# Post-norm transformer block with quantised projections, rotary attention and an MLP

A Trainium2 kernel in raw Bass, and a series of changes to it. Each change is traced through the code, then its result is given.

The kernel quantises 4096 rows of `x`, projects them, applies rotary tables, and stores split keys and queries to DRAM; these setup steps are listed in `BEFORE` and `SETUP_AT`. The first attention pass, which runs the `SETUP_AT` steps between its units, walks 32 blocks of 32 units: PE computes scores into PSUM, ACT takes exponentials into the `PB` ring, PE sums them against `V17` in `ACC`, and DVE saves each block. Some late units share their exponentials between ACT and a polynomial on DVE. Meanwhile Pool loads the MLP weights in 44 pieces and DVE checks that each survives a bf16 round trip; a flag then selects the exact or the general MLP, and another repeats attention with row maxima if the sums left their range. Explicit semaphores order all engines and transfers.

## The inputs

The reference program's inputs, by name, type and shape:

~~~text
L0_attn_x: float32 [1, 4096, 256]
L0_attn_Wqkv_w: float32 [256, 256]
L0_attn_Wqkv_b: float32 [256]
L0_attn_U: float32 [16, 32]
L0_attn_Wo_w: float32 [256, 256]
L0_ffn_w1_w: float32 [1024, 256]
L0_ffn_w1_s: float32 [1024]
L0_ffn_w2_w: float32 [1024, 256]
L0_ffn_w2_s: float32 [1024]
L0_ffn_h1_w: float32 [1024, 1024]
L0_ffn_h1_s: float32 [1024]
L0_ffn_h2_w: float32 [1024, 1024]
L0_ffn_h2_s: float32 [1024]
L0_ffn_w3_w: float32 [256, 1024]
L0_ffn_w3_s: float32 [256]
~~~

## The kernel

This version passes the check below. Parts that the changes do not touch are left out, as marked.

~~~python
import itertools
from contextlib import ExitStack
import numpy as np
import concourse.bass as bass
from concourse import mybir
F32, F32R, BF16, I32 = mybir.dt.float32, mybir.dt.float32r, mybir.dt.bfloat16, mybir.dt.int32
ALU = mybir.AluOpType
ACT = mybir.ActivationFunctionType
AX = mybir.AxisListType
P = 128
N, D, H = 4096, 256, 16
DK = D // H
HALF = DK // 2
NT = N // P
QW = 512
NQ = N // QW
TQ = QW // P
HT = NT // H
KT = N // P
DC = D // P
HID = 1024
HC = HID // P
VW = 32
BL = 4
NBLK = H // BL
KQ = 8
KEYS = KQ * P
QPB = KT // KQ
PAIRS = 2 * KT
NB_ALL = NQ * NBLK
SLOTS = 3
RING = 6
ROUND = 1.5 * 2.0 ** 23
EPS = 1e-5
YS = 2
XB, FB = 3, 4
WCHUNKS = (2 * DC * HID + 2 * HC * HID + HC * D) // QW
SUM_LOW, SUM_HIGH = 1e-26, 1e37
SHIFT = 0.04
WPIECES = [2 * DC * HID // QW, HC * HID // QW, HC * HID // QW, HC * D // QW]
XT, PR, KT_, KG, KN, KM, QT_, QN = "XT", "PR", "KT", "KG", "KN", "KM", "QT", "QN"
BEFORE = [(XT, 0, 0), (PR, 0, 0), (PR, 1, 0), (KT_, 0, 0), (KT_, 1, 0), (XT, 0, 1), (KG, 0, 0), (KG, 1, 0),
          (QT_, 0, 0), (QT_, 1, 0), (PR, 0, 1), (PR, 1, 1), (KN, 0, 0), (QN, 0, 0), (KT_, 0, 1), (KT_, 1, 1),
          (KG, 0, 1), (KG, 1, 1), (KN, 0, 1), (KM, 0, 1), (XT, 0, 2), (PR, 0, 2), (PR, 1, 2)]
SETUP_AT = {}
# ... lines 46 to 56 left out
AFTER = {(PR, 1, 0): [("keys", 0), ("quantise", 1), ("queries", 0)], (QN, 0, 0): [("quantise", 2)], (KM, 0, NQ - 1): [("queries", 1)]}
# ... lines 58 to 63 left out
USE = {_v: _k for _k, _v in enumerate(BEFORE + [SETUP_AT[_u] for _u in sorted(SETUP_AT)])}
assert len(USE) == len(BEFORE) + len(SETUP_AT)
LATE_AT = {1: ((0, 1), (2, 1), (11, 3)), 11: ((5, 1), (9, 1), (19, 1)), 14: ((12, 3), (17, 1), (26, 0)),
           25: ((22, 1), (24, 0), (30, 3))}
LATE_BLOCKS = range(7, NB_ALL - 1)
LATE = [KT * _b + _u for _b in LATE_BLOCKS for _u in LATE_AT]
LATE_NUMBER = {_u: _k for _k, _u in enumerate(LATE)}
PLACES = {}
for _b in LATE_BLOCKS:
    for _u, _at in LATE_AT.items():
        for _what, (_v, _place) in zip((0, 1, "sums"), _at):
            PLACES.setdefault((KT * _b + _v, _place), []).append((_what, KT * _b + _u))
ACT_PAIRS = [(_u, _s) for _u in range(NB_ALL * KT) for _s in range(1 if _u in LATE_NUMBER else 2)]
IN_UNIT = {}
for _p, (_u, _s) in enumerate(ACT_PAIRS):
    IN_UNIT.setdefault(_u, []).append(_p)
IN_RING = list(itertools.accumulate((int(_u not in LATE_NUMBER) for _u in range(NB_ALL * KT)), initial=0))
CHECK_UNITS = [_u for _u in range(166, 260) if _u % KT not in (0, 1, KT - 1)][:WCHUNKS]
POW2 = (1.0000001192092896, -0.6931469440460205, 0.24022120237350464, -0.05550713092088699, 0.009675541892647743,
        -0.001327647129073739)
LOG2E = 1.4426950408889634
TO_WHOLE = ROUND + 127.0
KEYS_AT, CONSTS_AT = {1: 24, 2: 56, 3: 88}, {1: 27, 2: 59, 3: 91}
class Steps:
    def __init__(self, eng, sem, base=0):
        self.eng, self.sem, self.base, self.n = eng, sem, base, 0
    def did(self, ins):
        ins.then_inc(self.sem, 1)
        self.n += 1
    def settle(self):
        self.eng.wait_ge(self.sem, self.base + self.n)
def postln_block(nc, a, out):
    ctx = ExitStack()
    with ctx:
        def sb(name, shape, dt):
            return ctx.enter_context(nc.sbuf_tensor(name, shape, dt))
        def sem(name):
            return ctx.enter_context(nc.semaphore(name))
        KSD = nc.dram_tensor("KSD", (H, 2 * DK + 1, N), F32).ap()
        QSD = nc.dram_tensor("QSD", (H, 2 * DK + 2, N), F32).ap()
# ... lines 104 to 120 left out
        def scope(*shapes):
            with ExitStack() as life:
                return [life.enter_context(nc.sbuf_tensor(*shape)) for shape in shapes]
        def weight_tiles(life, exact):
            dt, tag = (F32R, "r") if exact else (F32, "f")
            return [life.enter_context(nc.sbuf_tensor(name + tag, shape, dt)) for name, shape in (
                ("w12", [P, 2, DC, HID]), ("wh1", [P, HC, HID]), ("wh2", [P, HC, HID]), ("w3", [P, HC, D]))]
# ... lines 128 to 140 left out
        with ExitStack() as life:
            _, EXP = scope(("below_EXP", [P, (2 * DC + HC) * HID], F32), ("EXP", [P, 7, 2 * QW], F32))
# ... lines 143 to 160 left out
            ("TD", [P, 4 * QW], F32), ("TP", [P, 4 * QW], F32),
            ("xg", [P, 2, TQ, D], F32), ("xq", [P, TQ, D], F32), ("qb", [P, TQ, D], BF16),
            ("rq", [P, TQ, H, DK], F32), ("rk", [P, TQ, H, DK], F32), ("rkT", [P, 2, QW], F32),
            ("sqq", [P, 2, QW], F32R), ("sqk", [P, 2, QW], F32R),
            ("qhl", [P, 2, 2, QW], F32R), ("khl", [P, 2, 2, QW], F32R),
            ("sqr", [H, QW], F32R), ("kcr", [H, KEYS], F32R),
            ("rotq", [P, 2, NT, HALF], F32), ("rotk", [P, 2, HT * H * HALF], F32), ("bias", [P, D], F32),
            ("UTt", [2 * DK, P], F32), ("gblk", [P, P], F32), ("ones", [P, KEYS], F32),
            ("nbk", [P, 2, H], F32R), ("kmp", [H, 4 * H], F32))
        PS = ctx.enter_context(nc.psum_tensor("PS", [P, 8, QW], F32))
        ACC, MISC = PS[:, 6, :], PS[:, 7, :]
        MISCB = MISC.bitcast(BF16).rearrange("p (a b) -> p a b", b=P)
        W = TD[:, 0:1024].rearrange("p (w c d) -> p w c d", w=2, d=D)
        WA = TD[:, 1024:2048].rearrange("p (w c d) -> p w c d", w=2, d=D)
        WB = TP[:, 0:1024].rearrange("p (w c d) -> p w c d", w=2, d=D)
        WSG = TP[:, 1024:1536].bitcast(BF16).rearrange("p (w c d) -> p w c d", w=2, d=D)
        wc = [yq[:, :, :].rearrange("p i d -> p (i d)")[:, k * QW:(k + 1) * QW] for k in range(2)]
        wc16 = [qTb[:, 4 * k:4 * k + 4, :].rearrange("p a b -> p (a b)") for k in range(2)]
        consts_in, weights_in, x_in = sem("consts_in"), sem("weights_in"), [sem(f"x_in{k}") for k in range(2)]
        dve_set, pe_set = sem("dve_set"), sem("pe_set")
        dve_p, dve_c = sem("dve_p"), sem("dve_c")
        x_used, q_ready, proj_saved, qT_saved = sem("x_used"), sem("q_ready"), sem("proj_saved"), sem("qT_saved")
        rq_ready, rk_ready, rk_saved = sem("rq_ready"), sem("rk_ready"), sem("rk_saved")
        setup_full, setup_read = sem("setup_full"), sem("setup_read")
        q_high, k_high, q_abs, k_abs = sem("q_high"), sem("k_high"), sem("q_abs"), sem("k_abs")
        consts_ready, dve_s = sem("consts_ready"), sem("dve_s")
        q_out, k_out = [sem(f"q_out{g}") for g in range(NQ)], [sem(f"k_out{g}") for g in range(NQ)]
        qn_out, consts_out = [sem(f"qn_out{g}") for g in range(NQ)], [sem(f"consts_out{b}") for b in range(NBLK)]
        attended = sem("attended")
        y_back, x_back = sem("y_back"), sem("x_back")
        w_in = {e: [sem(f"w_in{k}_{e}") for k in range(4)] for e in (True, False)}
        w_count = {True: [1, 1, 16 * WPIECES[2], 1], False: [16] * 4}
        wc_in, dve_w, weights_checked = [sem(f"wc_in{k}") for k in range(2)], sem("dve_w"), sem("weights_checked")
        stored = sem("stored")
        poly_scores, poly_read, poly_ready, late_free, dve_e = (sem("poly_scores"), sem("poly_read"), sem("poly_ready"),
                                                                sem("late_free"), sem("dve_e"))
        def attempt(tag, rows):
            at = {name: sem(f"{name}_{tag}") for name in (
                "scores_ready", "probs_ready", "probs_free", "acc_saved", "y_ready", "dve_step")}
            for name in ("k_in", "q_in", "y_out"):
                at[name] = [sem(f"{name}{k}_{tag}") for k in range(2)]
            at["rows"] = rows
            return at
        def wait_alone(eng, *waits):
            waits = [(sem, value if isinstance(value, int) else eng.to_reg(value)) for sem, value in waits]
            eng.wait_ge(consts_in, 16)
            for sem, value in waits:
                eng.wait_ge(sem, value)
        first, again = attempt("first", 3 * DK + 1), attempt("again", 3 * DK + 2)
        sums_checked, sums_T, flag_ready = sem("sums_checked"), sem("sums_T"), sem("flag_ready")
# ... lines 211 to 233 left out
        K_DVE_F = {True: 50, False: 25}
# ... lines 235 to 252 left out
        def sums_pe(pe, at, unit, hb):
            kt = unit % KT
            c, u = divmod(kt, HT)
            for i in range(BL):
                h = hb * BL + i
                ins = pe.matmul(ACC[i * VW:i * VW + DK + 1, :], V17[:, HT * h + u, c, :],
                                PB[:, (2 * unit + i // 2) % RING, (i % 2) * QW:(i % 2 + 1) * QW],
                                start=kt == 0, stop=kt == KT - 1, tile_position=(0, i * VW))
            ins.then_inc(at["probs_free"], 1)
        def attend_pe(pe, at, n0, blocks, one):
            units = blocks * KT
# ... lines 264 to 274 left out
        def attend_act(act, at, n0, blocks, one):
            for pair in range(2 * blocks * KT):
                act.wait_ge(at["scores_ready"], n0 * PAIRS + (pair + 1 + one))
                if pair >= RING or one:
                    act.wait_ge(at["probs_free"], n0 * KT + (max(0, (pair - RING) // 2 + 1) + one))
                slot = 2 * (pair % SLOTS)
                act.activation(PB[:, pair % RING, :], PS[:, slot:slot + 2, :].rearrange("p a b -> p (a b)"),
                               ACT.Exp).then_inc(at["probs_ready"], 1)
        def attend_dve(v, at, n0, blocks, one):
            sums = accS[:, :].rearrange("p (b f) -> p b f", f=VW)
            for b in range(blocks):
                s = Steps(v, at["dve_step"], n0 * 2 + (2 * b + 2 * one))
                v.wait_ge(at["probs_free"], n0 * KT + (b * KT + KT + one))
                if b > 0 or one:
                    v.wait_ge(at["y_ready"], n0 + (b + one))
# ... lines 290 to 298 left out
        y_rows = a["y"].rearrange("(n r) (q c) -> n (r q) c", n=NB_ALL, c=H * DK)
        def load_keys(sp, at, q):
            hb, k = divmod(q % (NBLK * QPB), QPB)
            ks = KSD.rearrange("(s e) r k -> e r s k", e=2)
            for e in range(2):
                for r0, r1, to in ((0, 2 * DK, 0), (DK, 2 * DK, 2 * DK)):
                    sp.dma_start(KSL[64 * e + to:64 * e + to + r1 - r0, q % 2, :, :].bitcast(F32),
                                 ks[e, r0:r1, 2 * hb:2 * hb + 2, k * KEYS:(k + 1) * KEYS]).then_inc(at["k_in"][q % 2], 16)
        def load_consts(sp, at, q):
            hb = q // QPB % NBLK
            ks = KSD.rearrange("(s e) r k -> e r s k", e=2)
            for e in range(2):
                sp.dma_start(KSL[64 * e + 3 * DK:64 * e + 3 * DK + 1, q % 2, :, :].bitcast(F32),
                             ks[e, 2 * DK:2 * DK + 1, 2 * hb:2 * hb + 2, 0:KEYS]).then_inc(at["k_in"][q % 2], 16)
        def load_queries(sp, at, b, j):
            hb = b % NBLK
            qs = QSD.rearrange("(s e) r k -> e r s k", e=2)
            for e in range(2):
                for r0, r1, to in ((0, DK, 0), (0, at["rows"] - DK, DK)):
                    sp.dma_start(QSL[64 * e + to:64 * e + to + r1 - r0, b % 2, :, :].bitcast(F32),
                                 qs[e, r0:r1, 2 * hb:2 * hb + 2, bass.ds(j * QW, QW)]).then_inc(at["q_in"][b % 2], 16)
        def attend_sp(sp, at, n0, j0, blocks, one):
            def spill(b):
                sp_wait(at["y_ready"], n0 + (b + 1 + one))
                row = y_rows[bass.ds(n0 + b, 1)].rearrange("a p c -> (a p) c") if one else y_rows[b]
                sp.dma_start(row, Y[:, b % YS, :, :].rearrange("p h f -> p (h f)")).then_inc(at["y_out"][b % YS], 16)
# ... lines 325 to 343 left out
        BANKS = (7, 0, 1, 2, 3, 4, 5)
# ... lines 345 to 382 left out
        def setup_act(act, what, i, g):
            use = USE[what, i, g]
            bank = PS[:, bank_number[use], :]
            if use < len(BEFORE) and what in (XT, KT_, KG, QT_):
                act.wait_ge(setup_full, use + 1)
                if what == XT:
                    if g:
                        act.wait_ge(setup_full, USE[PR, 1, g - 1] + 1)
                    act.copy(qTb[:, :, :].rearrange("p a b -> p (a b)"), bank.bitcast(BF16)).then_inc(qT_saved, 1)
                elif what == KT_:
                    if g:
                        act.wait_ge(setup_full, USE[KG, i, g - 1] + 1)
                    act.copy(rkT[:, i, :], bank).then_inc(rk_saved, 1)
                else:
                    hl, high, out, count = (khl, k_high, k_out, 128) if what == KG else (qhl, q_high, q_out, 64)
                    if i == 0 and g:
                        act.wait_ge(out[g - 1], count)
                    act.copy(hl[:, 0, i, :], bank).then_inc(high, 1)
            if what == KG and i == 1:
                act.wait_ge(k_high, 2 * g + 2)
                if g:
                    act.wait_ge(setup_full, USE[KN, 0, g - 1] + 1)
                act.activation(sqk[:, :, :], khl[:, 0, :, :].bitcast(F32), ACT.Abs).then_inc(k_abs, 1)
            if what == QT_ and i == 1:
                act.wait_ge(q_high, 2 * g + 2)
                if g:
                    act.wait_ge(setup_full, USE[QN, 0, g - 1] + 1)
                act.activation(sqq[:, :, :], qhl[:, 0, :, :].bitcast(F32), ACT.Abs).then_inc(q_abs, 1)
# ... lines 411 to 425 left out
        def rotate_queries(v, s, g):
            t = [TD[:, k * QW:(k + 1) * QW].rearrange("p (i h f) -> p i h f", i=TQ, f=HALF) for k in range(4)]
            src = V17[:, g * TQ:(g + 1) * TQ, :, 0:DK]
            cos, sin = (rotq[:, k, g * TQ:(g + 1) * TQ, :].unsqueeze(2).to_broadcast([P, TQ, H, HALF]) for k in range(2))
            even, odd = src[:, :, :, 0:DK:2], src[:, :, :, 1:DK:2]
            if g:
                v.wait_ge(rq_ready, 2 * g)
            for k, (x, y) in enumerate(((even, cos), (odd, sin), (even, sin), (odd, cos))):
                s.did(v.tensor_tensor(t[k], x, y, ALU.mult))
            s.settle()
            if g:
                v.wait_ge(setup_full, USE[QT_, 1, g - 1] + 1)
            v.tensor_tensor(rq[:, :, :, 0:HALF], t[0], t[1], ALU.subtract).then_inc(rq_ready, 1)
            v.tensor_tensor(rq[:, :, :, HALF:DK], t[2], t[3], ALU.add).then_inc(rq_ready, 1)
        def keys_of(x):
            return x.rearrange("p i c f -> p (i c) f").rearrange("p (h k) f -> p h k f", h=TQ // HT)
        def rotate_keys(v, s, g):
            t = [TP[:, k * QW:(k + 1) * QW].rearrange("p (h k f) -> p h k f", h=TQ // HT, f=HALF) for k in range(4)]
            cos, sin = (rotk[:, k, :].rearrange("p (k f) -> p k f", f=HALF).unsqueeze(1).to_broadcast(
                [P, TQ // HT, HT * H, HALF]) for k in range(2))
            rkv = keys_of(rk[:, :, :, :])
            src = keys_of(V17[:, g * TQ:(g + 1) * TQ, :, 0:DK])
            even, odd = src[:, :, :, 0:DK:2], src[:, :, :, 1:DK:2]
            if g:
                v.wait_ge(rk_ready, 2 * g)
            for k, (x, y) in enumerate(((even, cos), (odd, sin), (even, sin), (odd, cos))):
                s.did(v.tensor_tensor(t[k], x, y, ALU.mult))
            s.settle()
            if g:
                v.wait_ge(setup_full, USE[KT_, 1, g - 1] + 1)
            v.tensor_tensor(rkv[:, :, :, 0:HALF], t[0], t[1], ALU.subtract).then_inc(rk_ready, 1)
            v.tensor_tensor(rkv[:, :, :, HALF:DK], t[2], t[3], ALU.add).then_inc(rk_ready, 1)
        def setup_dve(v, s, what, i, g):
# ... lines 459 to 461 left out
            if what == XT:
                if before:
                    v.wait_ge(qT_saved, g + 1)
                    v.nop().then_inc(setup_read, 1)
                else:
                    v.wait_ge(setup_full, use + 1)
# ... lines 468 to 470 left out
                    v.wait_ge(qT_saved, g + 1)
                    v.nop().then_inc(setup_read, 1)
            elif what == PR:
                m = mx[:, g % 2, :, :]
# ... lines 475 to 485 left out
            elif what == KT_:
                if before:
                    v.wait_ge(rk_saved, 2 * g + i + 1)
                    v.nop().then_inc(setup_read, 1)
                else:
                    v.wait_ge(setup_full, use + 1)
                    v.tensor_copy(rkT[:, i, :], bank).then_inc(rk_saved, 1)
                    v.wait_ge(rk_saved, 2 * g + i + 1)
                    v.nop().then_inc(setup_read, 1)
            elif what in (KG, QT_):
                hl, high, out, count = (khl, k_high, k_out, 128) if what == KG else (qhl, q_high, q_out, 64)
                v.wait_ge(setup_full, use + 1)
                if i == 0 and g:
                    v.wait_ge(out[g - 1], count)
                    v.wait_ge(k_abs if what == KG else q_abs, g)
                if not before:
                    v.tensor_copy(hl[:, 0, i, :], bank).then_inc(high, 1)
# ... lines 503 to 513 left out
            elif what == KM:
                v.wait_ge(setup_full, use + 1)
                v.tensor_reduce(kmp[:, H:H + 1], bank[0:H, 0:H], AX.X, ALU.max).then_inc(setup_read, 1)
                v.wait_ge(setup_read, use + 1)
                if g > 1:
                    v.wait_ge(consts_out[g // 2 - 1], 16)
                v.tensor_scalar(kcr[:, :], ones[0:H, :], kmp[:, H:H + 1], -SHIFT, ALU.mult, ALU.mult).then_inc(consts_ready, 1)
            for task, n in AFTER.get((what, i, g), []):
                if task == "quantise":
                    quantise(v, s, n)
                elif task == "keys":
                    rotate_keys(v, s, n)
                else:
                    rotate_queries(v, s, n)
        def store_setup(sp, what, i, g):
            if what == XT and g + 1 < NQ and g:
                sp.wait_ge(x_used, g)
                load_x(sp, g + 1)
            if what == KG and i == 1:
                sp.wait_ge(setup_read, USE[KG, 1, g] + 1)
                for p in range(2):
                    for half in range(2):
                        for u in range(2):
                            sp.dma_start(KSD[2 * g + u, (1 - p) * DK:(2 - p) * DK, half * (N // 2):(half + 1) * (N // 2)].rearrange(
                                "f (c k) -> c f k", c=8), khl[:, p, half, u * 256:(u + 1) * 256].bitcast(F32)).then_inc(k_out[g], 16)
            if what == QT_ and i == 1:
                sp.wait_ge(setup_read, USE[QT_, 1, g] + 1)
                for p in range(2):
                    for half in range(2):
                        sp.dma_start(QSD[8 * half:8 * half + 8, p * DK:(p + 1) * DK, g * QW:(g + 1) * QW],
                                     qhl[:, p, half, :].bitcast(F32)).then_inc(q_out[g], 16)
            if what == QN:
                sp.wait_ge(setup_read, USE[QN, 0, g] + 1)
                sp.dma_start(QSD[:, 2 * DK:2 * DK + 1, g * QW:(g + 1) * QW].rearrange("h a k -> (h a) k"),
                             sqr[:, :].bitcast(F32)).then_inc(qn_out[g], 16)
            if what == KM:
                b = g // 2
                sp.wait_ge(consts_ready, b + 1)
                sp.dma_start(KSD[BL * b:BL * b + BL, 2 * DK:2 * DK + 1, 0:KEYS].rearrange("h a k -> (h a) k"),
                             kcr[BL * b:BL * b + BL, :].bitcast(F32)).then_inc(consts_out[b], 16)
        x_rows = a["x"].rearrange("(t p) d -> p t d", p=P)
        def load_x(sp, g):
            sp.dma_start(xg[:, g % 2, :, :], x_rows[:, g * TQ:(g + 1) * TQ, :]).then_inc(x_in[g % 2], 16)
        def first_scores_pe(pe, at, pair):
            unit, s = ACT_PAIRS[pair]
# ... lines 559 to 581 left out
        def first_sums_pe(pe, at, unit):
            hb, kt = unit // KT % NBLK, unit % KT
            c, u = divmod(kt, HT)
            if unit in LATE_NUMBER:
                pe.wait_ge(poly_ready, LATE_NUMBER[unit] + 1)
            pe.wait_ge(at["probs_ready"], IN_UNIT[unit][-1] + 1)
            for i in range(BL):
# ... lines 589 to 593 left out
                ins = pe.matmul(ACC[i * VW:i * VW + DK + 1, :], V17[:, HT * h + u, c, :],
                                probs[:, (i % 2) * QW:(i % 2 + 1) * QW],
                                start=kt == 0, stop=kt == KT - 1, tile_position=(0, i * VW))
            ins.then_inc(late_free if unit in LATE_NUMBER else at["probs_free"], 1)
        def first_pe(pe, at):
            def place(unit, n):
                for what, late in PLACES.get((unit, n), []):
                    if what == "sums":
                        first_sums_pe(pe, at, late)
                    else:
                        late_scores_pe(pe, at, late, what)
            pe.wait_ge(setup_read, len(BEFORE))
            for pair in range(SLOTS):
                first_scores_pe(pe, at, pair)
            for unit in range(NB_ALL * KT):
                place(unit, 0)
                for pair in IN_UNIT[unit]:
                    if pair + SLOTS < len(ACT_PAIRS):
                        pe.wait_ge(at["probs_ready"], pair + 1)
                        first_scores_pe(pe, at, pair + SLOTS)
                    if pair == IN_UNIT[unit][0]:
                        place(unit, 1)
                if unit in SETUP_AT:
                    setup_pe(pe, *SETUP_AT[unit])
                place(unit, 2)
                if unit % KT == 0:
                    pe.wait_ge(at["acc_saved"], unit // KT + 1)
                if unit not in LATE_NUMBER:
                    first_sums_pe(pe, at, unit)
                place(unit, 3)
        def first_act(act, at):
            for pair, (unit, s) in enumerate(ACT_PAIRS):
                act.wait_ge(at["scores_ready"], pair + 1)
                if unit in LATE_NUMBER:
                    if LATE_NUMBER[unit] == 0:
                        act.wait_ge(weights_checked, WCHUNKS)
                    if LATE_NUMBER[unit] >= 2:
                        act.wait_ge(late_free, LATE_NUMBER[unit] - 1)
                    probs = late_act[LATE_NUMBER[unit] % 2]
                else:
                    n = 2 * IN_RING[unit] + s
                    if n >= RING:
                        act.wait_ge(at["probs_free"], (n - RING) // 2 + 1)
                    probs = PB[:, n % RING, :]
                slot = 2 * (pair % SLOTS)
                act.activation(probs, PS[:, slot:slot + 2, :].rearrange("p a b -> p (a b)"),
                               ACT.Exp).then_inc(at["probs_ready"], 1)
                if s == 1 and unit - 2 in SETUP_AT:
                    setup_act(act, *SETUP_AT[unit - 2])
# ... lines 643 to 654 left out
            s.settle()
            s.did(v.tensor_tensor(ey, ey, ee, ALU.mult))
            s.settle()
            for c in (3, 2, 1):
                s.did(v.scalar_tensor_tensor(ey, ey, POW2[c], ee, ALU.add, ALU.mult))
                s.settle()
            if k >= 2:
                v.wait_ge(late_free, k - 1)
            v.scalar_tensor_tensor(late_dve[k % 2], ey, POW2[0], et, ALU.add, ALU.mult).then_inc(poly_ready, 1)
            v.wait_ge(poly_ready, k + 1)
        def check_dve(v, s, n):
            piece, ready = weight_piece(True, n)
            v.wait_ge(wc_in[n % 2], 16 * (n // 2 + 1))
            s.did(v.tensor_copy(wc16[0], piece.bitcast(F32)))
            s.settle()
            s.did(v.tensor_tensor(wc[0], piece.bitcast(F32), wc16[0], ALU.is_equal))
            s.settle()
            s.did(v.tensor_tensor(same[:, :], same[:, :], wc[0], ALU.mult))
            s.settle()
            v.nop().then_inc(weights_checked, 1)
            if n + 1 in itertools.accumulate(WPIECES) and ready is not w_in[True][2]:
                v.nop().then_inc(ready, 1)
        def first_dve(v, s, at):
            e, c = Steps(v, dve_e), Steps(v, dve_w)
            for unit in range(NB_ALL * KT):
                if unit in SETUP_AT:
                    setup_dve(v, s, *SETUP_AT[unit])
                if unit == CHECK_UNITS[0]:
                    c.did(v.memset(same[:, :], 1.0))
                    c.settle()
                if unit in CHECK_UNITS:
                    check_dve(v, c, CHECK_UNITS.index(unit))
                if unit in LATE_NUMBER:
                    exponentials_dve(v, e, unit)
                if unit % KT == KT - 1:
                    block_dve(v, at, unit // KT)
        def block_dve(v, at, b):
            sums = accS[:, :].rearrange("p (b f) -> p b f", f=VW)
            s = Steps(v, at["dve_step"], 2 * b)
            v.wait_ge(at["probs_free"], IN_RING[KT * b + KT])
            if b > 0:
                v.wait_ge(at["y_ready"], b)
# ... lines 697 to 710 left out
        def first_sp(sp, at):
            for unit in range(NB_ALL * KT):
                if unit - 1 in SETUP_AT:
                    store_setup(sp, *SETUP_AT[unit - 1])
                if unit % KQ == KQ - 2:
                    q = unit // KQ + 2
                    if q < NB_ALL * QPB and q not in [QPB * b for b in KEYS_AT]:
                        scored(sp, at, q - 1)
                        load_keys(sp, at, q)
                        if q >= NBLK * QPB and q % QPB < 2:
                            load_consts(sp, at, q)
                for b in KEYS_AT:
                    if unit == KEYS_AT[b]:
                        scored(sp, at, QPB * b - 1)
                        for g in (2 * b, 2 * b + 1):
                            sp.wait_ge(k_out[g], 128)
                        load_keys(sp, at, QPB * b)
                    if unit == CONSTS_AT[b]:
                        sp.wait_ge(consts_out[b], 16)
                        load_consts(sp, at, QPB * b)
                    if unit == CONSTS_AT[b] + 6:
                        load_consts(sp, at, QPB * b + 1)
                b = unit // KT
                if unit % KT == 17 and b + 1 < NB_ALL:
                    if (b + 1) % NBLK == 0:
                        sp.wait_ge(q_out[(b + 1) // NBLK], 64)
                        sp.wait_ge(qn_out[(b + 1) // NBLK], 16)
                    load_queries(sp, at, b + 1, (b + 1) // NBLK)
                if unit % KT == 3 and b > 0:
                    spill_first(sp, at, b - 1)
            spill_first(sp, at, NB_ALL - 1)
        def spill_first(sp, at, b):
            sp.wait_ge(at["y_ready"], b + 1)
            sp.dma_start(y_rows[b], Y[:, b % YS, :, :].rearrange("p h f -> p (h f)")).then_inc(at["y_out"][b % YS], 16)
# ... lines 745 to 761 left out
        def maxima_pe(pe):
            pe.nop().then_inc(m_done, 1)
            for k in range(2):
                pe.nop().then_inc(half_used[k], 1)
            with pe.Fori(0, H) as h:
                pe.wait_ge(m_in, h * 64 + 64)
# ... lines 768 to 775 left out
                pe.wait_ge(negmax_ready, h + 1)
                pe.transpose(PS[0:NT, 0, 0:P], negmax, ident[:, :]).then_inc(negmaxT_ready, 1)
                pe.nop().then_inc(m_done, 1)
        def maxima_dve(v):
            v.nop().then_inc(mrow_ready, 1)
            v.nop().then_inc(mrow_out, 1)
            with v.Fori(0, H) as h:
                for t in range(NT):
# ... lines 784 to 786 left out
                for k in range(2):
                    v.wait_ge(half_used[k], h * NT + (NT + 1))
                v.tensor_reduce(negmax, rowmax, AX.X, ALU.max, negate=True).then_inc(negmax_ready, 1)
                v.wait_ge(negmaxT_ready, h + 1)
                v.wait_ge(mrow_out, h * 32 + 1)
# ... lines 792 to 796 left out
        def sums_left_range(eng):
            eng.wait_ge(flag_ready, 1)
            return eng.value_load(flag[0:1, 0:1], min_val=0, max_val=1) == 1
        def feed(eng, program):
            eng.wait_ge(flag_ready, 1)
            inexact = eng.value_load(flag[0:1, 1:2], min_val=0, max_val=1)
            with eng.If(inexact == 0):
                program(eng, True)
            with eng.If(inexact == 1):
                program(eng, False)
        def weight_piece(exact, n):
            w12, wh, w3 = mlp[exact][5:8]
            tiles = [w12[:, :, :, :].rearrange("p w c n -> p (w c n)"), wh[0][:, :, :].rearrange("p c n -> p (c n)"),
                     wh[1][:, :, :].rearrange("p c n -> p (c n)"), w3[:, :, :].rearrange("p c n -> p (c n)")]
            for k in range(4):
                if n < WPIECES[k]:
                    return tiles[k][:, n * QW:(n + 1) * QW], w_in[exact][k]
                n -= WPIECES[k]
# ... lines 815 to 837 left out
            def load_x(g):
                k = g % XB * TQ
                for s in range(4):
                    sp.dma_start(xb[s * VW:(s + 1) * VW, k:k + TQ, :], x_v[g, s]).then_inc(x_back, 16)
# ... lines 842 to 860 left out
        def feed_pe(pe, exact):
            _, _, qb2, _, _, w12, wh, w3, hidden, x1p = mlp[exact]
            NP = 2 if exact else 1
# ... lines 864 to 952 left out
            def part_o(g):
                act.wait_ge(yT_ready, g + 1)
                act.copy(qTb[:, :, :], MISCB[:, 0:8, :]).then_inc(yT_saved, 1)
# ... lines 956 to 987 left out
        def feed_dve(v, exact):
            xb, yb, qb2, SL, hf, _, _, _, hidden, x1p = mlp[exact]
            def split(sf, whole, parts, ready):
                sf.did(v.tensor_copy(parts[0], whole))
                sf.settle()
                v.tensor_tensor(parts[1], whole, parts[0], ALU.subtract).then_inc(ready, 1)
            def split_x1(sf, g):
                v.wait_ge(x1T_saved, g + 1)
                split(sf, SL[:, :, :], [x1p[:, r, :, :] for r in range(2)], x1_split)
# ... lines 997 to 1011 left out
            def norms(sf, call, x1_of, out_of):
# ... lines 1013 to 1038 left out
                for k, src, ready in todo:
                    for i in range(TQ):
                        ins = v.tensor_scalar(src[:, i, :], src[:, i, :], mv[:, k, i, 0:1], rs[:, 1, k, i:i + 1],
                                              ALU.subtract, ALU.mult)
                    ins.then_inc(ready, 1)
                if x1_of is not None:
                    wait_alone(v, (x1_ready, x1_of + 1))
# ... lines 1046 to 1054 left out
            def residual(sf, g):
# ... lines 1056 to 1060 left out
                sf.did(v.tensor_tensor(xg, yq[:, :, :], xg, ALU.add))
            def body(g, more, first, base):
                sf = Steps(v, dve_f, base)
                gate(sf, g)
# ... lines 1065 to 1086 left out
            K = K_DVE_F[exact]
# ... lines 1088 to 1093 left out
        @block.sync
        def _(sp):
            for dst, src in ((ident[:, :], a["ident"]), (gblk[:, :], a["mask"]), (UTt[:, :], a["UT"]),
                             (rotq[:, :, :, :], a["rotq"]), (rotk[:, :, :], a["rotk"]), (bias[:, :], a["bias"]),
                             (s3[:, :], a["s3"]), (s12[:, :, :], a["s12"])):
                sp.dma_start(dst, src).then_inc(consts_in, 16)
            for k, w in enumerate(("Wqkv", "Wo")):
                sp.dma_start(W[:, k, :, :], a[w].rearrange("(c p) d -> p c d", p=P)).then_inc(weights_in, 16)
            load_x(sp, 0)
            load_x(sp, 1)
            for v in BEFORE:
                store_setup(sp, *v)
                if v == (KM, 0, 1):
                    for g in range(2):
                        sp.wait_ge(k_out[g], 128)
                    for q in range(2):
                        load_keys(sp, first, q)
                    sp.wait_ge(q_out[0], 64)
                    sp.wait_ge(qn_out[0], 16)
                    load_queries(sp, first, 0, 0)
                    sp.wait_ge(consts_out[0], 16)
                    for q in range(2):
                        load_consts(sp, first, q)
            first_sp(sp, first)
            with sp.If(sums_left_range(sp)):
                for k in range(2):
                    sp.wait_ge(first["y_out"][k], 16 * (NB_ALL // 2))
                maxima_sp(sp)
                sp.wait_ge(again["dve_step"], 2)
                with sp.Fori(0, NQ) as j:
                    attend_sp(sp, again, j * NBLK, j, NBLK, 1)
                for k in range(2):
                    sp.wait_ge(again["y_out"][k], 16 * (NB_ALL // 2) + 1)
            for k in range(2):
                sp.wait_ge(first["y_out"][k], 16 * (NB_ALL // 2))
            sp.wait_ge(attended, 1)
            feed(sp, feed_sp)
        @block.gpsimd
        def _(pool):
            pool.wait_ge(setup_read, len(USE))
            pool.wait_ge(q_out[NQ - 1], 64)
            pool.wait_ge(k_out[NQ - 1], 128)
            pool.wait_ge(qn_out[NQ - 1], 16)
            pool.wait_ge(consts_out[NBLK - 1], 16)
            for n in range(WCHUNKS):
                pool.wait_ge(first["probs_free"], IN_RING[CHECK_UNITS[n]] - 3)
                if n >= 2:
                    pool.wait_ge(weights_checked, n - 1)
                pool.dma_start(weight_piece(True, n)[0], a["mlp"][:, n * QW:(n + 1) * QW]).then_inc(wc_in[n % 2], 16)
            pool.wait_ge(late_free, len(LATE))
            unit = KT * (NB_ALL - 1)
            for n in range(WCHUNKS):
                piece, ready = weight_piece(True, n)
                if ready is w_in[True][2]:
                    unit += 1
                    pool.wait_ge(first["probs_free"], IN_RING[unit])
                    pool.dma_start(piece, a["mlp"][:, n * QW:(n + 1) * QW]).then_inc(ready, 16)
            pool.wait_ge(attended, 1)
            feed(pool, feed_pool)
        @block.tensor
        def _(pe):
            pe.wait_ge(consts_in, 16 * 8)
            pe.wait_ge(dve_set, 3)
            ins = pe.matmul(PS[:, 0, 0:2 * DC], ones[:, 0:P], sm[:, 0, 0:2 * DC], start=True, stop=True)
            ins.then_inc(pe_set, 1)
            pe.wait_ge(dve_set, 7)
            for k in range(2):
                for c in range(DC):
                    ins = pe.matmul(PS[:, 1 + k, c * P:(c + 1) * P], ones[:, 0:P], accS[:, (k * DC + c) * P:(k * DC + c + 1) * P],
                                    start=True, stop=True)
            ins.then_inc(pe_set, 1)
            pe.matmul(PS[:, 3, 0:P], UTt[:, :], UTt[:, :], start=True, stop=True).then_inc(pe_set, 1)
            pe.wait_ge(dve_set, 8)
            for k in range(2):
                for c in range(DC):
                    for r in range(DC):
                        ins = pe.transpose(MISCB[:, k * 4 + c * 2 + r, :], WSG[:, k, r, c * P:(c + 1) * P], identb[:, :])
            ins.then_inc(pe_set, 1)
            pe.wait_ge(dve_set, 13)
            for v in BEFORE:
                setup_pe(pe, *v)
            first_pe(pe, first)
            pe.wait_ge(sums_checked, 2)
            for k in range(2):
                ins = pe.transpose(MISC[0:1, k * P:(k + 1) * P], sm[:, 5, k:k + 1], ident[:, :])
            ins.then_inc(sums_T, 1)
            with pe.If(sums_left_range(pe)):
                maxima_pe(pe)
                pe.nop().then_inc(again["scores_ready"], 1)
                pe.nop().then_inc(again["probs_free"], 1)
                with pe.Fori(0, NQ) as j:
                    attend_pe(pe, again, j * NBLK, NBLK, 1)
            feed(pe, feed_pe)
        @block.scalar
        def _(act):
            for v in BEFORE:
                setup_act(act, *v)
            first_act(act, first)
            with act.If(sums_left_range(act)):
                act.nop().then_inc(again["probs_ready"], 1)
                with act.Fori(0, NQ) as j:
                    attend_act(act, again, j * NBLK, NBLK, 1)
            feed(act, feed_act)
        @block.vector
        def _(v):
            s = Steps(v, dve_p)
            v.wait_ge(consts_in, 16 * 8)
            v.tensor_copy(identb[:, :], ident[:, :]).then_inc(dve_set, 1)
            v.memset(ones[:, :], 1.0).then_inc(dve_set, 1)
            v.wait_ge(weights_in, 32)
            v.tensor_reduce(sm[:, 0, 0:2 * DC], W.rearrange("p w c d -> p (w c) d"), AX.X, ALU.add,
                            apply_absolute_value=True).then_inc(dve_set, 1)
            s.did(v.memset(epsc[:, :], EPS))
            s.did(v.memset(V17[:, :, :, DK:DK + 1], 1.0))
# ... lines 1208 to 1212 left out
            for k in range(4):
                v.tensor_scalar(accS[:, k * P:(k + 1) * P], ident[:, :], sm[:, 1, k:k + 1], None, ALU.mult).then_inc(dve_set, 1)
            v.wait_ge(pe_set, 1)
            s.did(v.tensor_reduce(sm[:, 2, 0:2], PS[:, 0, 0:4].rearrange("p (w c) -> p w c", w=2), AX.X, ALU.add))
# ... lines 1217 to 1223 left out
            s.settle()
            v.tensor_tensor(WSG, WA, WB, ALU.subtract).then_inc(dve_set, 1)
            for half in range(2):
                s.did(v.tensor_scalar(nbk[:, half, 8 * half:8 * half + 8], gblk[:, 0:P:DK], DK ** 0.5, None, ALU.mult))
            s.settle()
            v.wait_ge(pe_set, 4)
            v.tensor_copy(alpha[:, 0, :], PS[:, 1, 0:D]).then_inc(dve_set, 1)
            v.tensor_copy(alpha[:, 1, :], PS[:, 2, 0:D]).then_inc(dve_set, 1)
            v.tensor_tensor(gblk[:, :], PS[:, 3, 0:P], gblk[:, :], ALU.mult).then_inc(dve_set, 1)
            v.tensor_copy(sgn[:, :, :, :].rearrange("p w c d -> p (w c d)"),
                          MISCB[:, 0:8, :].rearrange("p a b -> p (a b)")).then_inc(dve_set, 1)
            v.memset(ACC, 0.0).then_inc(dve_set, 1)
            v.wait_ge(dve_set, 13)
            s = Steps(v, dve_s)
            quantise(v, s, 0)
            for k in BEFORE:
                setup_dve(v, s, *k)
            v.nop().then_inc(first["acc_saved"], 1)
            first_dve(v, s, first)
            s = Steps(v, dve_c)
            sums = LS[:, :, :].rearrange("p n h -> p (n h)")
            okay = accS[:, :]
            v.wait_ge(first["y_ready"], NB_ALL)
            s.did(v.tensor_scalar(okay, sums, SUM_LOW, None, ALU.is_ge))
            s.settle()
            s.did(v.scalar_tensor_tensor(okay, sums, SUM_HIGH, okay, ALU.is_le, ALU.mult))
            s.settle()
            v.tensor_reduce(sm[:, 5, 0:1], okay, AX.X, ALU.min).then_inc(sums_checked, 1)
            v.wait_ge(weights_checked, WCHUNKS)
            v.tensor_reduce(sm[:, 5, 1:2], same[:, :], AX.X, ALU.min).then_inc(sums_checked, 1)
            v.wait_ge(sums_T, 1)
# ... lines 1255 to 1257 left out
            with v.If(sums_left_range(v)):
# ... lines 1259 to 1262 left out
                v.memset(ACC, 0.0).then_inc(again["acc_saved"], 2)
                v.nop().then_inc(again["y_ready"], 1)
                for k in range(YS):
                    v.nop().then_inc(again["y_out"][k], 1)
                with v.Fori(0, NQ) as j:
                    attend_dve(v, again, j * NBLK, NBLK, 1)
            v.nop().then_inc(attended, 1)
            feed(v, feed_dve)
def kernel(**inputs):
# ... lines 1272 to 1275 left out
    def rot_tables(pos):
        inv = (f(1.0) / f(10000.0) ** (np.arange(HALF, dtype=f) / f(HALF))).astype(f)
        ang = (pos[..., None].astype(f) * inv).astype(f)
        return np.stack([np.cos(ang), np.sin(ang)]).astype(f)
# ... lines 1280 to 1282 left out
    def rows(w, n):
        w = np.asarray(w)
        return np.ascontiguousarray(w.T.reshape(n, P, w.shape[0]).transpose(1, 0, 2))
    arrays = {
# ... lines 1287 to 1289 left out
        "UT": np.ascontiguousarray(np.tile(np.asarray(inputs["L0_attn_U"]).T, (1, P // DK))),
# ... lines 1291 to 1298 left out
        "fold": np.tile(np.eye(VW, dtype=f), (P // VW, 1)),
# ... lines 1300 to 1304 left out
    args = {k: nc.dram_tensor(f"in_{k}", v.shape, mybir.dt.from_np(v.dtype), kind="ExternalInput").ap()
            for k, v in arrays.items()}
    args["y"] = nc.dram_tensor("y", (P, N // P * D), F32).ap()
    out = nc.dram_tensor("out", (N, D), F32, kind="ExternalOutput").ap()
# ... lines 1309 to 1312 left out
~~~

## The check

Each version is built for the chip and then run in the instruction-level simulator with its race detector on. The run must end, and the outputs must be finite and agree with the reference within bounds. A version can fail by a data race (a PSUM bank conflict among them), a semaphore race, a deadlock, NaN or inf, wrong values, a read of memory that it has not written, or a refusal by the build. The simulator fills memory that was never written with NaN and refuses most reads of bytes that still belong to an earlier tile.

## Change 1, to the kernel above

This one passes the check and is taken as given; a later change starts from it.

~~~diff
--- before.py
+++ after.py
@@ -170,13 +170,14 @@
         PS = ctx.enter_context(nc.psum_tensor("PS", [P, 8, QW], F32))
         ACC, MISC = PS[:, 6, :], PS[:, 7, :]
         MISCB = MISC.bitcast(BF16).rearrange("p (a b) -> p a b", b=P)
+        SGNB = PS[:, 4, :].bitcast(BF16).rearrange("p (a b) -> p a b", b=P)
         W = TD[:, 0:1024].rearrange("p (w c d) -> p w c d", w=2, d=D)
         WA = TD[:, 1024:2048].rearrange("p (w c d) -> p w c d", w=2, d=D)
         WB = TP[:, 0:1024].rearrange("p (w c d) -> p w c d", w=2, d=D)
         WSG = TP[:, 1024:1536].bitcast(BF16).rearrange("p (w c d) -> p w c d", w=2, d=D)
         wc = [yq[:, :, :].rearrange("p i d -> p (i d)")[:, k * QW:(k + 1) * QW] for k in range(2)]
         wc16 = [qTb[:, 4 * k:4 * k + 4, :].rearrange("p a b -> p (a b)") for k in range(2)]
-        consts_in, weights_in, x_in = sem("consts_in"), sem("weights_in"), [sem(f"x_in{k}") for k in range(2)]
+        consts_in, tables_in, weights_in, x_in = sem("consts_in"), sem("tables_in"), sem("weights_in"), [sem(f"x_in{k}") for k in range(2)]
         dve_set, pe_set = sem("dve_set"), sem("pe_set")
         dve_p, dve_c = sem("dve_p"), sem("dve_c")
         x_used, q_ready, proj_saved, qT_saved = sem("x_used"), sem("q_ready"), sem("proj_saved"), sem("qT_saved")
~~~

## Change 2, to the kernel above

~~~diff
--- before.py
+++ after.py
@@ -625,8 +625,6 @@
             for pair, (unit, s) in enumerate(ACT_PAIRS):
                 act.wait_ge(at["scores_ready"], pair + 1)
                 if unit in LATE_NUMBER:
-                    if LATE_NUMBER[unit] == 0:
-                        act.wait_ge(weights_checked, WCHUNKS)
                     if LATE_NUMBER[unit] >= 2:
                         act.wait_ge(late_free, LATE_NUMBER[unit] - 1)
                     probs = late_act[LATE_NUMBER[unit] % 2]
~~~

The change removes the wait on `weights_checked` that `first_act` made before the activation of the first late unit. Two things are to be checked: whether the first writes to `late_act` are still ordered after every read by `check_dve` of bytes they share, and whether the Pool queue's check loads into those bytes have landed before `first_act` writes there.

`weight_tiles` lays out `w12` and `wh1` first, 4096 plus 8192 elements per partition. `below_EXP` takes the same 12288, which puts `EXP`, home of the late probabilities, at the start of `wh2`. One late activation writes `2 * QW` = 1024 elements, one of the seven rows of `EXP`; the first row is pieces 24 and 25, and every other row lies in later pieces. `CHECK_UNITS` is 166 to 190, then 194 to 212, so DVE reads piece 25 at unit 194.

The first late unit is 225 and its ACT pair is 450. PE issues those scores in unit 223, as `pair + SLOTS` with pair 447, ahead of unit 224's `acc_saved` wait. The wait before that, at unit 192 for 7, covers DVE through `block_dve` of unit 191. Setup adds nothing, since `pool.wait_ge(setup_read, len(USE))` precedes every load. ACT's write therefore follows the check of piece 24 but is unordered with the `is_equal` read of piece 25.

Pool issues piece 25 at `probs_free` 191, and its landing is counted in `wc_in[1]`. The highest count of it awaited ahead of the activation is piece 23's 192, while piece 25 needs 208, so the load can overlap the write as well.

Verdict: it fails with a data race.

Result: the version failed with a data race.

~~~text
RaceCondition: Single-core race (core 0)
WRITE(EXP) without proper synchronization with prior op READ(wh2r) which is DVE instruction #436, but this WRITE is only synchronized with DVE instructions through #434.
Prior Instruction I-27446 : DVE TensorTensor wait:S[dve_w]>=77 out=[dt.float32@yq_set:[[1024, 128], [1, 512]]] in=[dt.float32@wh2r_set+512:[[8192, 128], [1, 512]], dt.bfloat16@qTb_set:[[1024, 128], [1, 512]]] op=AluOpType.is_equal  update:S[dve_w]++1
Current Instruction I-19963 : ACT Activation wait:S[scores_ready_first]>=451 out=[dt.float32@EXP_set:[[7168, 128], [1, 1024]]] in=[dt.float32@PS_set:[[4096, 128], [1, 1024]], 0, 1, 0] func=ActivationFunctionType.Exp  update:S[probs_ready_first]++1
~~~

## Change 3, to the kernel above

~~~diff
--- before.py
+++ after.py
@@ -189,8 +189,8 @@
         attended = sem("attended")
         y_back, x_back = sem("y_back"), sem("x_back")
         w_in = {e: [sem(f"w_in{k}_{e}") for k in range(4)] for e in (True, False)}
-        w_count = {True: [1, 1, 16 * WPIECES[2], 1], False: [16] * 4}
-        wc_in, dve_w, weights_checked = [sem(f"wc_in{k}") for k in range(2)], sem("dve_w"), sem("weights_checked")
+        w_count = {True: [16 * n * (1 + (k == 2)) for k, n in enumerate(WPIECES)], False: [16] * 4}
+        dve_w, weights_checked = sem("dve_w"), sem("weights_checked")
         stored = sem("stored")
         poly_scores, poly_read, poly_ready, late_free, dve_e = (sem("poly_scores"), sem("poly_read"), sem("poly_ready"),
                                                                 sem("late_free"), sem("dve_e"))
@@ -625,8 +625,6 @@
             for pair, (unit, s) in enumerate(ACT_PAIRS):
                 act.wait_ge(at["scores_ready"], pair + 1)
                 if unit in LATE_NUMBER:
-                    if LATE_NUMBER[unit] == 0:
-                        act.wait_ge(weights_checked, WCHUNKS)
                     if LATE_NUMBER[unit] >= 2:
                         act.wait_ge(late_free, LATE_NUMBER[unit] - 1)
                     probs = late_act[LATE_NUMBER[unit] % 2]
@@ -664,7 +662,8 @@
             v.wait_ge(poly_ready, k + 1)
         def check_dve(v, s, n):
             piece, ready = weight_piece(True, n)
-            v.wait_ge(wc_in[n % 2], 16 * (n // 2 + 1))
+            first_of_tile = sum(WPIECES[:w_in[True].index(ready)])
+            v.wait_ge(ready, 16 * (n - first_of_tile + 1))
             s.did(v.tensor_copy(wc16[0], piece.bitcast(F32)))
             s.settle()
             s.did(v.tensor_tensor(wc[0], piece.bitcast(F32), wc16[0], ALU.is_equal))
@@ -672,8 +671,6 @@
             s.did(v.tensor_tensor(same[:, :], same[:, :], wc[0], ALU.mult))
             s.settle()
             v.nop().then_inc(weights_checked, 1)
-            if n + 1 in itertools.accumulate(WPIECES) and ready is not w_in[True][2]:
-                v.nop().then_inc(ready, 1)
         def first_dve(v, s, at):
             e, c = Steps(v, dve_e), Steps(v, dve_w)
             for unit in range(NB_ALL * KT):
@@ -1136,10 +1133,9 @@
             pool.wait_ge(qn_out[NQ - 1], 16)
             pool.wait_ge(consts_out[NBLK - 1], 16)
             for n in range(WCHUNKS):
-                pool.wait_ge(first["probs_free"], IN_RING[CHECK_UNITS[n]] - 3)
-                if n >= 2:
-                    pool.wait_ge(weights_checked, n - 1)
-                pool.dma_start(weight_piece(True, n)[0], a["mlp"][:, n * QW:(n + 1) * QW]).then_inc(wc_in[n % 2], 16)
+                pool.wait_ge(first["probs_free"], IN_RING[CHECK_UNITS[n]] - 1)
+                piece, ready = weight_piece(True, n)
+                pool.dma_start(piece, a["mlp"][:, n * QW:(n + 1) * QW]).then_inc(ready, 16)
             pool.wait_ge(late_free, len(LATE))
             unit = KT * (NB_ALL - 1)
             for n in range(WCHUNKS):
~~~

The change replaces `wc_in` with the `w_in[True]` semaphores, drops Pool's wait on `weights_checked`, and removes the same wait from `first_act`. Two things are to be checked: whether `first_act` writes `late_act` only after `check_dve` has read any bytes they share, and whether each count of `ready` awaited in `check_dve` proves that piece `n` itself has landed.

Checks run at units 166 to 190 and 194 to 212 of DVE's loop. `below_EXP` takes the 12288 elements of `w12` plus `wh1`, so the first 1024 elements of `EXP`, written by a late activation, are pieces 24 and 25 of `wh2`. ACT writes them for pair 450, whose scores PE issues in unit 223. PE's latest `acc_saved` wait is then unit 192's, which covers DVE through unit 191. Piece 25 is checked at unit 194, so this place is unordered.

An earlier fault lies at unit 166. Pieces 0 to 7 each add 16 to `w_in[True][0]`. Pool issues pieces 0, 1 and 2 at `probs_free` 165, 166 and 167, and none of those waits concerns a landing. The Trainium skill's DMA page says that each of 16 engines posts its own +1 and that in-flight loads sharing a semaphore fill each other's counts.

DVE's wait for 16 can thus pass on 15 increments of piece 0 and one of a later piece, with part of piece 0 missing. Unit 166 precedes the late write of unit 225, so this is met first.

Verdict: it fails with a semaphore race.

Result: the version failed with a semaphore race.

~~~text
SemaphoreRace: DVE (I-27191) waits for semaphore $154 w_in0_True >= 16, which can be met by Pool (I-1859) (incremented it to 16) and also by Pool (I-1863) (incremented it to 48): on hardware the wait may pass after either.
~~~

## Change 4, on top of change 1

~~~diff
--- before.py
+++ after.py
@@ -78,7 +78,8 @@
 for _p, (_u, _s) in enumerate(ACT_PAIRS):
     IN_UNIT.setdefault(_u, []).append(_p)
 IN_RING = list(itertools.accumulate((int(_u not in LATE_NUMBER) for _u in range(NB_ALL * KT)), initial=0))
-CHECK_UNITS = [_u for _u in range(166, 260) if _u % KT not in (0, 1, KT - 1)][:WCHUNKS]
+CHECK_UNITS = [_u for _u in range(172, 260) if _u % KT not in (0, 1, KT - 1)][:WCHUNKS]
+PIECES = 6
 POW2 = (1.0000001192092896, -0.6931469440460205, 0.24022120237350464, -0.05550713092088699, 0.009675541892647743,
         -0.001327647129073739)
 LOG2E = 1.4426950408889634
@@ -191,7 +192,7 @@
         y_back, x_back = sem("y_back"), sem("x_back")
         w_in = {e: [sem(f"w_in{k}_{e}") for k in range(4)] for e in (True, False)}
         w_count = {True: [1, 1, 16 * WPIECES[2], 1], False: [16] * 4}
-        wc_in, dve_w, weights_checked = [sem(f"wc_in{k}") for k in range(2)], sem("dve_w"), sem("weights_checked")
+        wc_in, dve_w, weights_checked = [sem(f"wc_in{k}") for k in range(PIECES)], sem("dve_w"), sem("weights_checked")
         stored = sem("stored")
         poly_scores, poly_read, poly_ready, late_free, dve_e = (sem("poly_scores"), sem("poly_read"), sem("poly_ready"),
                                                                 sem("late_free"), sem("dve_e"))
@@ -526,6 +527,11 @@
                     rotate_keys(v, s, n)
                 else:
                     rotate_queries(v, s, n)
+        def store_keys(eng, g, p):
+            for half in range(2):
+                for u in range(2):
+                    eng.dma_start(KSD[2 * g + u, (1 - p) * DK:(2 - p) * DK, half * (N // 2):(half + 1) * (N // 2)].rearrange(
+                        "f (c k) -> c f k", c=8), khl[:, p, half, u * 256:(u + 1) * 256].bitcast(F32)).then_inc(k_out[g], 16)
         def store_setup(sp, what, i, g):
             if what == XT and g + 1 < NQ and g:
                 sp.wait_ge(x_used, g)
@@ -1104,17 +1110,16 @@
             load_x(sp, 1)
             for v in BEFORE:
                 store_setup(sp, *v)
-                if v == (KM, 0, 1):
-                    for g in range(2):
-                        sp.wait_ge(k_out[g], 128)
-                    for q in range(2):
-                        load_keys(sp, first, q)
+                if v == (KG, 1, 1):
                     sp.wait_ge(q_out[0], 64)
                     sp.wait_ge(qn_out[0], 16)
                     load_queries(sp, first, 0, 0)
+                if v == (KM, 0, 1):
                     sp.wait_ge(consts_out[0], 16)
-                    for q in range(2):
-                        load_consts(sp, first, q)
+                    load_consts(sp, first, 0)
+                    for g in range(2):
+                        sp.wait_ge(k_out[g], 128)
+                    load_keys(sp, first, 0)
             first_sp(sp, first)
             with sp.If(sums_left_range(sp)):
                 for k in range(2):
@@ -1168,10 +1173,10 @@
             for k in range(2):
                 for c in range(DC):
                     for r in range(DC):
-                        ins = pe.transpose(MISCB[:, k * 4 + c * 2 + r, :], WSG[:, k, r, c * P:(c + 1) * P], identb[:, :])
+                        ins = pe.transpose(SGNB[:, k * 4 + c * 2 + r, :], WSG[:, k, r, c * P:(c + 1) * P], identb[:, :])
             ins.then_inc(pe_set, 1)
             pe.wait_ge(dve_set, 13)
-            for v in BEFORE:
+            for v in BEFORE[1:]:
                 setup_pe(pe, *v)
             first_pe(pe, first)
             pe.wait_ge(sums_checked, 2)
@@ -1187,8 +1192,20 @@
             feed(pe, feed_pe)
         @block.scalar
         def _(act):
+            for dst, src in ((ident[:, :], a["ident"]), (gblk[:, :], a["mask"]), (UTt[:, :], a["UT"])):
+                act.dma_start(dst, src).then_inc(consts_in, 16)
+            for dst, src in ((bias[:, :], a["bias"]), (rotk[:, :, :], a["rotk"]), (rotq[:, :, :, :], a["rotq"]),
+                             (s3[:, :], a["s3"]), (s12[:, :, :], a["s12"])):
+                act.dma_start(dst, src).then_inc(tables_in, 16)
             for v in BEFORE:
                 setup_act(act, *v)
+                if v == (KG, 1, 1):
+                    store_keys(act, 1, 0)
+            act.wait_ge(consts_out[0], 16)
+            load_consts(act, first, 1)
+            for g in range(2):
+                act.wait_ge(k_out[g], 128)
+            load_keys(act, first, 1)
             first_act(act, first)
             with act.If(sums_left_range(act)):
                 act.nop().then_inc(again["probs_ready"], 1)
~~~

The change moves `CHECK_UNITS`, enlarges `wc_in`, issues constant and key transfers from ACT, transposes into `SGNB`, and starts PE at `BEFORE[1:]`. Two things are to be checked: whether PE fills the bank copied into `sgn` and raises `setup_full` as often as its waiters expect, and whether each constant tile has one writer and is complete once `consts_in` reaches `16 * 8`.

The transposes now fill `SGNB`, bank 4, while DVE still copies `MISCB[:, 0:8, :]`, bank 7, into `sgn`. Until `pe.wait_ge(dve_set, 13)` PE writes banks 0 to 4, and that copy is the twelfth of the 13 increments, so it reads a bank PE has not filled. PE also enters 22 of the 23 steps, dropping `(XT, 0, 0)`, for which `setup_act` still awaits `setup_full` at 1. This place fails, after the constants are in.

SP's block still loads eight tiles, `ident` first, each adding 16 to `consts_in`: 128 in all. ACT's new loops load all eight again, three of them on `consts_in`, which totals 176. ACT's first instruction is its `ident` load, with no wait before it. SP and ACT own separate queue rows, and the Trainium skill's DMA page orders transfers by a waited completion semaphore alone.

The two writes of `ident` are unordered before DVE or PE starts. Those bytes agree, but on a chip 128 no longer proves eight complete tiles, and a late `gblk` load would overwrite DVE's in-place product.

Verdict: it fails with a data race.

Result: the version failed with a data race.

~~~text
RaceCondition: Single-core race (core 0)
WRITE(ident) without proper synchronization with prior op WRITE(ident) that updates consts_in to 16, but this WRITE only waited on consts_in >= 0. Both are SDMA packets (numbered per (queue, engine) ring, over the whole run, in the order their producers registered them): prior is packets on HWDGE queue of SP (qSPDynamicHW) engines 0,1,2,3,4,5,6,7,8,9,10,11,12,13,14,15 (#0 on engine 0); current is packets on HWDGE queue of Activation (qActDynamicHW) engines 0,1,2,3,4,5,6,7,8,9,10,11,12,13,14,15 (#0 on engine 0): different DMA queues, and nothing but a waited semaphore orders packets across queu [cut]
[cut]
~~~

## Change 5, to the kernel above

~~~diff
--- before.py
+++ after.py
@@ -189,8 +189,8 @@
         attended = sem("attended")
         y_back, x_back = sem("y_back"), sem("x_back")
         w_in = {e: [sem(f"w_in{k}_{e}") for k in range(4)] for e in (True, False)}
-        w_count = {True: [1, 1, 16 * WPIECES[2], 1], False: [16] * 4}
-        wc_in, dve_w, weights_checked = [sem(f"wc_in{k}") for k in range(2)], sem("dve_w"), sem("weights_checked")
+        w_count = {True: [16 * n * (1 + (k == 2)) for k, n in enumerate(WPIECES)], False: [16] * 4}
+        dve_w, weights_checked = sem("dve_w"), sem("weights_checked")
         stored = sem("stored")
         poly_scores, poly_read, poly_ready, late_free, dve_e = (sem("poly_scores"), sem("poly_read"), sem("poly_ready"),
                                                                 sem("late_free"), sem("dve_e"))
@@ -664,7 +664,8 @@
             v.wait_ge(poly_ready, k + 1)
         def check_dve(v, s, n):
             piece, ready = weight_piece(True, n)
-            v.wait_ge(wc_in[n % 2], 16 * (n // 2 + 1))
+            first_of_tile = sum(WPIECES[:w_in[True].index(ready)])
+            v.wait_ge(ready, 16 * (n - first_of_tile + 1))
             s.did(v.tensor_copy(wc16[0], piece.bitcast(F32)))
             s.settle()
             s.did(v.tensor_tensor(wc[0], piece.bitcast(F32), wc16[0], ALU.is_equal))
@@ -672,8 +673,6 @@
             s.did(v.tensor_tensor(same[:, :], same[:, :], wc[0], ALU.mult))
             s.settle()
             v.nop().then_inc(weights_checked, 1)
-            if n + 1 in itertools.accumulate(WPIECES) and ready is not w_in[True][2]:
-                v.nop().then_inc(ready, 1)
         def first_dve(v, s, at):
             e, c = Steps(v, dve_e), Steps(v, dve_w)
             for unit in range(NB_ALL * KT):
@@ -1136,10 +1135,9 @@
             pool.wait_ge(qn_out[NQ - 1], 16)
             pool.wait_ge(consts_out[NBLK - 1], 16)
             for n in range(WCHUNKS):
-                pool.wait_ge(first["probs_free"], IN_RING[CHECK_UNITS[n]] - 3)
-                if n >= 2:
-                    pool.wait_ge(weights_checked, n - 1)
-                pool.dma_start(weight_piece(True, n)[0], a["mlp"][:, n * QW:(n + 1) * QW]).then_inc(wc_in[n % 2], 16)
+                pool.wait_ge(first["probs_free"], IN_RING[CHECK_UNITS[n]] - 1)
+                piece, ready = weight_piece(True, n)
+                pool.dma_start(piece, a["mlp"][:, n * QW:(n + 1) * QW]).then_inc(ready, 16)
             pool.wait_ge(late_free, len(LATE))
             unit = KT * (NB_ALL - 1)
             for n in range(WCHUNKS):
~~~

The change lets weight check loads increment `w_in[True]` instead of `wc_in`, drops Pool's wait on `weights_checked`, and rewrites `w_count`. Two things are to be checked: whether `ready` reaching `16 * (n - first_of_tile + 1)` proves that piece `n` has landed whatever other loads are in flight, and whether the new `w_count` values equal all increments each `w_in[True]` semaphore receives, reloads included.

`WPIECES` is 8, 16, 16, 4, so pieces 0 to 7 all add 16 to `w_in[True][0]`. Pool issues piece `n` at `probs_free` `IN_RING[CHECK_UNITS[n]] - 1`: 165, 166 and 167 for the first three. These counts say that PE has finished sums; they say nothing about a load having landed, so pieces 0, 1 and 2 can be in flight together.

For piece 0, `check_dve` waits for 16 at unit 166. The Trainium skill's DMA page states that a Pool-issued load raises its semaphore by one from each of 16 engines, which finish independently, and that early engines of a following load can fill the count. Fifteen increments from piece 0 and one from piece 1, or from piece 2, make 16. DVE's `tensor_copy` may then read part of piece 0 before it arrives.

The totals agree: 128, 256 and 64 for tiles 0, 1 and 3, and for tile 2 256 from the checks plus 256 from the reloads, the 512 in `w_count`. A full total proves a whole tile, but with loads that share the semaphore in flight together an intermediate count need not identify a single piece.

Verdict: it fails with a semaphore race.

Result: the version failed with a semaphore race.

~~~text
SemaphoreRace: DVE (I-27192) waits for semaphore $154 w_in0_True >= 16, which can be met by Pool (I-1859) (incremented it to 16) and also by Pool (I-1863) (incremented it to 48): on hardware the wait may pass after either.
~~~
